# A change to a kernel

A Trainium2 kernel in raw Bass. Each change is traced through the code before it is run; then its result is given, and at the end why.

## The inputs

From the reference program:

~~~python
kernel_name = 'mk_cond_seq_d4_seqx_r8_e91cf3'
~~~

The reference program's inputs, by name, type and shape:

~~~text
x: float32 [32, 128, 128]
itok_B_6_14: int32 [32]
condB_dt: float32 [32]
itok_B_34_63: int32 [32]
fside_Bx16xSxS_0: float32 [32, 16, 128, 128]
itok_B_0_15: int32 [32]
mask_Bx1xSxS_bk0: bool [32, 1, 128, 128]
L0_cond_ln_g: float32 [128]
L0_cond_ln_b: float32 [128]
L0_cond_subj_emb: float32 [32, 64]
L0_cond_hyp_w1: float32 [64, 128]
L0_cond_hyp_b1: float32 [128]
L0_cond_hyp_w2: float32 [128, 128]
L0_cond_hyp_b2: float32 [128]
L0_cond_sty_w1: float32 [128, 64]
L0_cond_sty_b1: float32 [64]
L0_cond_sty_w2: float32 [64, 256]
L0_cond_sty_b2: float32 [256]
L0_cond_router_w: float32 [128, 8]
L0_cond_exp_w1: float32 [8, 128, 512]
L0_cond_exp_b1: float32 [8, 512]
L0_cond_exp_w2: float32 [8, 512, 128]
L0_cond_exp_b2: float32 [8, 128]
L1_cond_A_grid: float32 [2, 128, 128]
L1_cond_B_grid: float32 [3, 128, 128]
L2_cond_W_ada: float32 [128, 256]
L2_cond_b_ada: float32 [256]
L2_cond_Wq: float32 [128, 128]
L2_cond_bq: float32 [128]
L2_cond_Wk: float32 [128, 128]
L2_cond_bk: float32 [128]
L2_cond_Wv: float32 [128, 128]
L2_cond_bv: float32 [128]
L2_cond_Wo: float32 [128, 128]
L2_cond_bo: float32 [128]
L2_cond_W1: float32 [128, 512]
L2_cond_b1: float32 [512]
L2_cond_W2: float32 [512, 128]
L2_cond_b2: float32 [128]
L2_cond_g2: float32 [128]
L2_cond_beta2: float32 [128]
L3_cond_down_W: float32 [32, 128]
L3_cond_down_b: float32 [32]
L3_cond_up_W: float32 [128, 32]
L3_cond_up_b: float32 [128]
L3_cond_expert_W: float32 [16, 32, 32]
L3_cond_expert_b: float32 [16, 32]
L3_cond_domain_emb: float32 [16, 32]
L3_cond_ln_gamma: float32 [128]
L3_cond_ln_beta: float32 [128]
~~~

## The kernel

This version passes the check below. Parts that the changes do not touch are left out, as marked.

~~~python
import math
from contextlib import ExitStack
import numpy as np
import concourse.bass as bass
from concourse import mybir
ALU = mybir.AluOpType
ACT = mybir.ActivationFunctionType
F32 = mybir.dt.float32
BF16 = mybir.dt.bfloat16
I32 = mybir.dt.int32
U32 = mybir.dt.uint32
U8 = mybir.dt.uint8
AX_X = mybir.AxisListType.X
B, S, D = 32, 128, 128
G = 4
NG = B // G
N = G * S
E, FF = 8, 512
FC = FF // 128
H, HD = 16, 8
HQ = 4
A, ED = 32, 16
# ... lines 23 to 30 left out
for _name, _width in (("ln_g", 1), ("ln_b", 1), ("hyp_b1", 1), ("hyp_b2", 1), ("sty_b1", 1), ("gamma_b", 1),
                      ("beta_b", 1), ("scale_b", 1), ("shift_b", 1), ("bq", 1), ("bk", 1), ("bo", 1), ("g2", 1),
                      ("beta2", 1), ("down_b", 1), ("ff_b1", FC), ("exp_b1", E * FC), ("head", H), ("freq", 1),
# ... lines 34 to 37 left out
for _name, _width in (("ident", 128), ("gradT", 128), ("ngradT", 128), ("hgrad2T", 128), ("A0", 128), ("B0", 128),
                      ("A1T", 128), ("B1T", 128), ("B2T", 128), ("subj", SE), ("hyp_w1", SH), ("hyp_w2", SH),
                      ("sty_w1", SH // 2), ("sty_w2", 2 * D), ("W_ada", 2 * D), ("router", E), ("Wq", D), ("Wk", D),
                      ("Wv", D), ("Wo", D), ("W1", FF), ("W2", FC * D), ("downT", A), ("upT", D), ("expert_b", A),
                      ("domain_emb", A), ("exp_b2", D)):
# ... lines 43 to 45 left out
class Signal:
    def __init__(self, sem, per, ahead=1):
        self.sem, self.per, self.ahead = sem, per, ahead
    def need(self, eng, g, k):
        value = g * self.per + (k + self.ahead)
        if not (isinstance(value, int) and value <= self.ahead):
            eng.wait_ge(self.sem, value)
def build(nc, t, out):
    with ExitStack() as ctx:
        def sb(name, shape, dt=F32):
            return ctx.enter_context(nc.sbuf_tensor(name, shape, dt))
        def sem(name):
            return ctx.enter_context(nc.semaphore(name))
        banks = [ctx.enter_context(nc.psum_tensor(f"bank{i}", [128, 512], F32)) for i in range(8)]
        def bank4(i):
# ... lines 61 to 70 stand in the diff
        dt_row = sb("dt_row", [128, B])
        mask_u8 = sb("mask_u8", [128, B, S], U8)
        ident_bf = sb("ident_bf", [128, 128], BF16)
        minus_half = sb("minus_half", [128, G])
        expert_T = sb("expert_T", [A, ED, A])
        def col(name, k=0):
            c = COLS[name][0] + k
            return cols[:, c:c + 1]
        def mat(name, k=None, p=128):
            c, w = MATS[name]
            if k is not None:
                c, w = c + 128 * k, 128
            return mats[0:p, c:c + w]
# ... lines 84 to 96 left out
        onehot_ed = sb("onehot_ed", [A, ED, B])
        onehot_v = sb("onehot_v", [ED, B])
        invalid = sb("invalid", [A, B])
        wsel = sb("wsel", [A, B, A])
        wtmp = sb("wtmp", [A, B, A])
        esel = sb("esel", [A, B])
        st0 = sb("st0", [128, G, 6])
        mv0 = sb("mv0", [128, G, 2])
        ve0 = sb("ve0", [128, G])
        rs0 = sb("rs0", [128, G])
        xn0 = sb("xn0", [128, G, D])
        hT = sb("hT", [128, G, S])
        st1 = sb("st1", [128, G, 6])
        mv1 = sb("mv1", [128, G, 2])
        ve1 = sb("ve1", [128, G])
        rs1 = sb("rs1", [128, G])
        amp = sb("amp", [128, G])
        off = sb("off", [128, G])
        hs = sb("hs", [128, G, S])
        lg = sb("lg", [128, G, E])
        top = sb("top", [128, G, 8])
        topi = sb("topi", [128, G, 8], U32)
        sel = sb("sel", [128, 2, G, E])
        lge = sb("lge", [128, G, E])
        gate = sb("gate", [128, G, E])
# ... lines 122 to 130 stand in the diff
        a1fT = sb("a1fT", [128, G, S])
        b1fT = sb("b1fT", [128, G, S])
        b2fT = sb("b2fT", [128, G, S])
        mix = sb("mix", [128, G, D])
        f1 = sb("f1", [128, G, D])
# ... lines 136 to 141 left out
        xn2 = sb("xn2", [128, G, D])
        xT = sb("xT", [128, G, S])
        xbT = sb("xbT", [128, G, S])
        qT = sb("qT", [128, G, S])
        kT = sb("kT", [128, G, S])
        v0 = sb("v0", [128, G, D])
# ... lines 148 to 153 stand in the diff
        cxT = sb("cxT", [128, G, S])
        x2 = sb("x2", [128, G, D])
        x2b = sb("x2b", [128, G, D])
# ... lines 157 to 160 left out
        xn3 = sb("xn3", [128, G, D])
        h2T = sb("h2T", [128, N])
        x3 = sb("x3", [128, G, D])
        x3T = sb("x3T", [128, N])
        hd = sb("hd", [A, G, S])
# ... lines 166 to 188 stand in the diff
        def signals(owner, per, names, ahead=1):
            for n in names.split():
                sig[n] = Signal(sem(n), per, ahead)
                owned.setdefault(owner, []).append(sig[n])
        signals("dve", 1, "a_var a_xn a_var1 a_hs a_lg a_lge a_gate a_gateT a_b2x")
        signals("pool", 1, "a_rstd a_rstd1")
        signals("act", 1, "a_hT a_exp")
# ... lines 196 to 201 stand in the diff
        signals("pool", 1, "b_vh b_a0f b_b0f b_xbT b_rstd2 b_rstd3 b_x2b b_rstd4 b_xg b_xo")
        signals("act", 1, "b_f0 b_kT b_x2 b_h2T b_x3T b_hd")
# ... lines 204 to 213 stand in the diff
        signals("dve", 1, "a_st0 a_mv0 a_st1 a_mv1 a_amp a_off a_offs")
        signals("dve", 1, "b_f1r b_st2 b_mv2 b_st3 b_mv3 b_st4 b_mv4")
        signals("dve", G, "c_rec", ahead=3)
        def need(eng, name, g, k=1):
            sig[name].need(eng, g, k)
        def did(ins, name):
            ins.then_inc(sig[name].sem, 1)
        def start(eng, owner):
            for s in owned[owner]:
                eng.sem_inc(s.sem, s.ahead)
        def pipeline(eng, passes):
            for i in (-1, 0, 1):
                passes(i, att=i >= 0, prev=i >= 1, tail=False, pre=True)
            with eng.Fori(2, NG - 1) as i:
                passes(i, att=True, prev=True, tail=True, pre=True)
            for i in (NG - 1, NG, NG + 1):
                passes(i, att=i < NG, prev=i <= NG, tail=True, pre=False)
        QB = H // HQ
# ... lines 232 to 235 left out
        def _(sync):
            sync.dma_start(cols[:, :], t["cols"]).then_inc(in_small, 16)
            sync.dma_start(mats[:, :], t["mats"]).then_inc(in_small, 16)
            sync.dma_start(ids[:, :, :].rearrange("p a b -> p (a b)"), t["ids"].partition_broadcast(128)).then_inc(in_small, 16)
# ... lines 240 to 252 stand in the diff
                need(sync, "b_xo", g)
                sync.dma_start(out[G * g:G * g + G].rearrange("b s d -> s b d"), xo[:, :, :]).then_inc(out_done, 16)
# ... lines 255 to 262 stand in the diff
            sync.wait_ge(out_done, 16 * (NG + 1))
        @block.gpsimd
        def _(pool):
# ... lines 266 to 268 left out
            pool.memset(h3[:, :, :], 1.0).then_inc(once["pool_const"], 1)
            pool.wait_ge(once["pool_const"], 3)
# ... lines 271 to 276 stand in the diff
                return onehot_ed[:, e, :].unsqueeze(2).to_broadcast([A, B, A])
            def ew(e):
                return expert_T[:, e, :].unsqueeze(1).to_broadcast([A, B, A])
            pool.tensor_tensor(wsel[:, :, :], ew(0), oh(0), ALU.mult).then_inc(pool_chain, 1)
            n = 1
            for e in range(1, ED):
# ... lines 283 to 285 left out
                pool.tensor_tensor(wsel[:, :, :], wsel[:, :, :], wtmp[:, :, :], ALU.add).then_inc(pool_chain, 1)
                n += 2
            pool.wait_ge(pool_chain, n)
            pool.tensor_tensor(wtmp[:, :, :], mats[0:A, 0:A].unsqueeze(1).to_broadcast([A, B, A]),
# ... lines 290 to 298 stand in the diff
                    need(pool, "b_mix", i)
                    did(pool.tensor_tensor(a0f[:, :, :], f0[:, :, :], mat("A0").unsqueeze(1).to_broadcast([128, G, D]), ALU.mult), "b_a0f")
                    need(pool, "b_df", i)
                    did(pool.tensor_tensor(b0f[:, :, :], f0[:, :, :], mat("B0").unsqueeze(1).to_broadcast([128, G, D]), ALU.mult), "b_b0f")
                if att:
                    subtract(i, 0)
                    need(pool, "b_v", i)
                    need(pool, "c_ctx_mm", i, 0)
                    for b in range(G):
                        last = pool.tensor_tensor(vh[:, b, :, 0:HD], v0[:, b, :].rearrange("p (h d) -> p h d", h=H),
                                                  rows[:, 0, :].rearrange("p (h d) -> p h d", h=H), ALU.add)
                    did(last, "b_vh")
                if pre:
                    rstd(i + 1, "b_var2", ve2, rs2, "b_rstd2")
                if prev:
                    rstd(i - 1, "b_var3", ve3, rs3, "b_rstd3")
                if att:
                    need(pool, "b_xT", i)
                    need(pool, "b_x2_mm", i, 0)
                    did(pool.tensor_tensor(xbT[:, :, :], xT[:, :, :], col("bo").unsqueeze(2).to_broadcast([128, G, S]), ALU.add), "b_xbT")
                if prev:
                    need(pool, "b_x3", i - 2)
                    did(pool.tensor_tensor(x2b[:, :, :], x2[:, :, :], rows[:, 1, :].unsqueeze(1).to_broadcast([128, G, D]), ALU.add), "b_x2b")
                if att:
                    subtract(i, 1)
                    subtract(i, 2)
# ... lines 325 to 335 left out
            def subtract(i, b):
# ... lines 337 to 341 left out
        def _(dve):
# ... lines 343 to 350 left out
            dve.tensor_copy(ident_bf[:, :], mat("ident"))
# ... lines 352 to 364 left out
            dve.tensor_scalar(invalid[:, :], valid[0:A, :], -1.0, 1.0, ALU.mult, ALU.add).then_inc(once["onehot_ed"], 1)
# ... lines 366 to 373 left out
            chain(dve.scalar_tensor_tensor(ang[:, 0, :], ang[:, 1, :], -PI_MID, ang[:, 2, :], ALU.mult, ALU.add))
            chain(dve.scalar_tensor_tensor(ang[:, 2, :], ang[:, 1, :], -PI_LO, ang[:, 0, :], ALU.mult, ALU.add))
            chain(dve.tensor_scalar(ang[:, 3, :], col("turn").to_broadcast([128, B]), TWO_PI, None, ALU.mult))
            chain(dve.tensor_tensor(ang[:, 3, :], ang[:, 3, :], ang[:, 2, :], ALU.add))
# ... lines 378 to 381 left out
            dve.tensor_scalar(hyp1T[:, :], banks[1][:, 0:B], col("hyp_b1"), 0.0, ALU.add, ALU.max).then_inc(once["hyp1T"], 1)
            dve.wait_ge(once["hyp2"], 1)
            dve.tensor_scalar(hyp2T[:, :], banks[2][:, 0:B], col("hyp_b2"), None, ALU.add).then_inc(once["hyp2T"], 1)
            dve.wait_ge(once["sty1"], 1)
            dve.tensor_scalar(sty1T[:, :], banks[3][0:SH // 2, 0:B], col("sty_b1")[0:SH // 2], 0.0, ALU.add, ALU.max).then_inc(once["sty1T"], 1)
            dve.wait_ge(once["sty2"], 1)
            chain(dve.tensor_scalar(gamT[:, :], banks[4][:, 0:B], col("gamma_b"), None, ALU.add))
            dve.tensor_scalar(betT[:, :], banks[4][:, B:2 * B], col("beta_b"), None, ALU.add)
            chain(dve.tensor_scalar(sp[:, 1, :], gamT[:, :], -1.0, None, ALU.mult))
            dve.tensor_tensor(sp[:, 1, :], gamT[:, :], sp[:, 1, :], ALU.max).then_inc(once["gam_abs"], 1)
            chain(dve.tensor_scalar(sp[:, 0, :], gamT[:, :], 0.0, 1e-8, ALU.max, ALU.add))
            dve.wait_ge(once["gam_ln"], 1)
            chain(dve.tensor_tensor(gamT[:, :], sp[:, 0, :], sp[:, 3, :], ALU.add))
            dve.wait_ge(once["silu_e"], 1)
            chain(dve.tensor_scalar(ang[:, 5, :], ang[:, 5, :], 1.0, None, ALU.add))
            chain(dve.reciprocal(ang[:, 5, :], ang[:, 5, :]))
            dve.tensor_tensor(ang[:, 4, :], ang[:, 4, :], ang[:, 5, :], ALU.mult).then_inc(once["silu"], 1)
            dve.wait_ge(once["ada"], 1)
            dve.tensor_scalar(scaleT[:, :], banks[5][:, 0:B], col("scale_b"), 1.0, ALU.add, ALU.add)
# ... lines 401 to 408 stand in the diff
                linked += 1
                did(ins, name)
                need(dve, name, g, linked)
            def moments(srcs, st, mv, ve, eps, g, signal_stats, signal_means, ready):
                for b, src in enumerate(srcs):
                    last = dve.bn_stats(st[:, b, :], src)
                did(last, signal_stats)
                need(dve, signal_stats, g)
                dve.nop(nofuse=True)
                for b in range(G):
                    last = dve.bn_aggr(mv[:, b, :], st[:, b, :])
# ... lines 420 to 439 stand in the diff
                did(dve.tensor_tensor(off[:, :], mv1[:, :, 0], amp[:, :], ALU.mult), "a_off")
            def style(g):
                need(dve, "a_off", g)
                did(dve.tensor_tensor(off[:, :], grp(betT, g), off[:, :], ALU.subtract), "a_offs")
                need(dve, "a_offs", g)
                need(dve, "a_hid_mm", g, 0)
# ... lines 446 to 451 stand in the diff
                need(dve, "a_lg", g)
                dve.nop(nofuse=True)
                for b in range(G):
                    last = dve.max(top[:, b, :], lg[:, b, :])
                link(last, "vec_a", g)
                did(dve.tensor_tensor(lge[:, :, :], lg[:, :, :], top[:, :, 0:1].to_broadcast([128, G, E]), ALU.subtract), "a_lge")
# ... lines 458 to 463 stand in the diff
                                             topi[:, :, k:k + 1].to_broadcast([128, G, E]), ALU.is_equal)
                link(last, "vec_a", g)
                link(dve.tensor_tensor(sel[:, 0, :, :], sel[:, 0, :, :], sel[:, 1, :, :], ALU.add), "vec_a", g)
                need(dve, "a_exp", g)
                link(dve.tensor_tensor(sel[:, 1, :, :], sel[:, 0, :, :], lge[:, :, :], ALU.mult), "vec_a", g)
                link(dve.tensor_reduce(gsum[:, :], sel[:, 1, :, :], AX_X, ALU.add), "vec_a", g)
                link(dve.reciprocal(grec[:, :], gsum[:, :]), "vec_a", g)
                did(dve.tensor_tensor(gate[:, :, :], sel[:, 1, :, :], grec[:, :].unsqueeze(2).to_broadcast([128, G, E]), ALU.mult), "a_gate")
            def layer0(g, more):
                nonlocal linked
                linked = 0
# ... lines 475 to 480 stand in the diff
                    if e == 2:
                        need(dve, "a_b2", g)
                        need(dve, "a_y", g, e)
                        did(dve.tensor_tensor(grp(xall, g), bank4(7), grp(xall, g), ALU.add), "a_b2x")
                        need(dve, "a_b2x", g)
                    need(dve, "a_y_mm", g, e + 1)
                    if e:
                        need(dve, "a_y", g, e)
                    for b in range(G):
# ... lines 490 to 517 stand in the diff
                need(dve, "c_ctx_mm", i, b + 1)
                pv = banks[6][:, 0:H * (HD + 1)].rearrange("p (h d) -> p h d", h=H)
                did(dve.reciprocal(rec[:, :], pv[:, :, HD]), "c_rec")
                need(dve, "c_rec", i, b + 1)
                need(dve, "c_cxT_mm", i, b)
                did(dve.tensor_tensor(cx[:, :, :], pv[:, :, 0:HD], rec[:, :].unsqueeze(2).to_broadcast([128, H, HD]), ALU.mult), "c_cx")
            def passes(i, att, prev, tail, pre):
                if att:
                    scores(i, 0)
                if tail:
                    need(dve, "b_rstd4", i - 2)
                    need(dve, "b_xg", i - 3)
                    for b in range(G):
                        last = dve.tensor_scalar(xn4[:, b, :], x4[:, b, :], mv4[:, b, 0:1], rs4[:, b:b + 1], ALU.subtract, ALU.mult)
                    did(last, "b_xn4")
                if pre:
# ... lines 534 to 537 left out
                    for dst, grid in ((b2fT, "B2T"), (a1fT, "A1T"), (b1fT, "B1T")):
                        last = dve.tensor_tensor(dst[:, :, :], bank4(7), mat(grid).unsqueeze(1).to_broadcast([128, G, S]), ALU.mult)
# ... lines 540 to 542 left out
                    did(dve.tensor_tensor(mix[:, :, :], bank4(7), a0f[:, :, :], ALU.subtract), "b_mix")
                if prev:
# ... lines 545 to 584 left out
                    did(dve.tensor_scalar(mask_c[:, :, :], grp(mask_u8, i + 1), MASKED, None, ALU.mult), "b_mask")
# ... lines 586 to 592 left out
                if prev:
                    need(dve, "b_ff_mm", i - 1)
                    need(dve, "b_x2b", i - 1)
                    did(dve.tensor_tensor(x3[:, :, :], bank4(7), x2b[:, :, :], ALU.add), "b_x3")
                if att:
                    scores(i, 3)
                if pre:
                    need(dve, "b_v_mm", i + 1)
                    need(dve, "b_vh", i)
                    did(dve.tensor_copy(v0[:, :, :], bank4(7)), "b_v")
                if att:
                    context(i, 2)
                if prev:
                    dve.tensor_copy(wc[:, :, :], grp(wsel, i - 1))
                    did(dve.tensor_copy(ec[:, :], grp(esel, i - 1)), "b_wc")
                    need(dve, "b_exp_mm", i - 1)
                    need(dve, "b_wc", i - 1)
                    for b in range(G):
                        last = dve.tensor_scalar(h3[0:A, b, :], banks[7][0:A, b * S:(b + 1) * S], ec[:, b:b + 1], None, ALU.add)
                    did(last, "b_h3")
                    need(dve, "b_up_mm", i - 1)
                    did(dve.tensor_tensor(x4[:, :, :], bank4(7), x3[:, :, :], ALU.add), "b_x4")
                    need(dve, "b_x4", i - 1)
                    moments([x4[:, b, :] for b in range(G)], st4, mv4, ve4, 1e-5, i - 1, "b_st4", "b_mv4", "b_var4")
            pipeline(dve, passes)
        @block.scalar
# ... lines 619 to 624 stand in the diff
            act.activation(sp[:, 2, :], sp[:, 1, :], ACT.Exp, scale=-1.0).then_inc(once["gam_exp"], 1)
            act.wait_ge(once["gam_exp"], 1)
            act.activation(sp[:, 3, :], sp[:, 2, :], ACT.Ln, bias=1.0).then_inc(once["gam_ln"], 1)
            act.wait_ge(once["sin"], 1)
            act.activation(ang[:, 5, :], ang[:, 4, :], ACT.Exp, scale=-1.0).then_inc(once["silu_e"], 1)
            def transposed(g):
                need(act, "a_xnT", g)
                need(act, "a_hs", g, 0)
                did(act.activation(hT[:, :, :].rearrange("p b s -> p (b s)"), banks[0][:, :], ACT.Identity, bias=col("ln_b"), scale=col("ln_g")), "a_hT")
            def layer0(g, more):
                for i in range(E * FC):
                    e, c = divmod(i, FC)
                    if i == 2:
# ... lines 638 to 645 stand in the diff
            with act.Fori(0, NG - 1) as g:
                layer0(g, True)
            layer0(NG - 1, False)
            need(act, "a_y", NG, 0)
            def evacuate(i, b):
                for r in range(QB):
                    need(act, "c_pT_mm", i, b * QB + r + 1)
                    if r == 0:
                        need(act, "c_ctx_mm", i, b)
                    did(act.activation(pT[:, HQ * r:HQ * r + HQ, :], banks[4 + r % 2][:, :].rearrange("p (h q) -> p h q", h=HQ), ACT.Copy), "c_pT")
            def context_T(i, b):
                need(act, "c_cxT_mm", i, b + 1)
                if b == 0:
                    need(act, "b_x2_mm", i, 0)
                did(act.activation(cxT[:, b, :], banks[6][:, 0:S], ACT.Copy), "c_cxT")
            def softmax(i, b):
                need(act, "c_sub", i, b + 1)
                did(act.activation(sc[:, b % 2, :, :], sc[:, b % 2, :, :], ACT.Exp), "c_exp")
            def passes(i, att, prev, tail, pre):
                if pre:
                    need(act, "b_f1", i)
                    need(act, "b_b0f", i)
                    did(act.activation(f0[:, :, :], grp(xall, i + 1), ACT.Copy), "b_f0")
                if prev:
                    evacuate(i - 1, 3)
                    context_T(i - 1, 3)
                if att:
# ... lines 673 to 700 left out
                if prev:
                    need(act, "b_x3T_mm", i - 1)
                    did(act.activation(x3T[:, :], banks[7][:, :], ACT.Copy), "b_x3T")
                if att:
                    context_T(i, 2)
                    softmax(i, 3)
                if prev:
                    need(act, "b_down_mm", i - 1)
                    did(act.activation(hd[:, :, :].rearrange("a b s -> a (b s)"), banks[7][0:A, :], ACT.Gelu, bias=col("down_b")[0:A]), "b_hd")
            pipeline(act, passes)
        @block.tensor
        def _(pe):
# ... lines 713 to 715 left out
            pe.matmul(banks[0][0:SE, 0:B], mat("subj", p=32), onehot[0:32, 0, :], start=True, stop=True).then_inc(once["se"], 1)
            pe.matmul(banks[6][0:A, 0:B], mat("expert_b", p=ED), onehot_v[:, :], start=True, stop=False)
            pe.matmul(banks[6][0:A, 0:B], mat("domain_emb", p=ED), onehot[0:ED, 1, :], start=False, stop=True).then_inc(once["esel"], 1)
            pe.wait_ge(once["seT"], 1)
            pe.matmul(banks[1][:, 0:B], mat("hyp_w1", p=SE), seT[:, :], start=True, stop=True).then_inc(once["hyp1"], 1)
            pe.wait_ge(once["hyp1T"], 1)
            pe.matmul(banks[2][:, 0:B], mat("hyp_w2"), hyp1T[:, :], start=True, stop=True).then_inc(once["hyp2"], 1)
            pe.wait_ge(once["hyp2T"], 1)
            pe.matmul(banks[3][0:SH // 2, 0:B], mat("sty_w1"), hyp2T[:, :], start=True, stop=True).then_inc(once["sty1"], 1)
            pe.wait_ge(once["sty1T"], 1)
            for k in range(2):
                last = pe.matmul(banks[4][:, B * k:B * k + B], mat("sty_w2", k, p=SH // 2), sty1T[:, :], start=True, stop=True)
            last.then_inc(once["sty2"], 1)
            pe.wait_ge(once["silu"], 1)
# ... lines 730 to 739 stand in the diff
                for b in range(G):
                    last = pe.transpose(bank4(0)[:, b, :], xn0[:, b, :], mat("ident"))
                did(last, "a_xnT")
            def layer0(g, more):
# ... lines 744 to 755 stand in the diff
                    if e + 1 < E:
                        for c in range(FC):
                            first(FC * (e + 1) + c)
                    if e == 1:
                        need(pe, "a_gate", g)
                        need(pe, "a_gateT", g, 0)
                        for b in range(G):
                            last = pe.transpose(banks[2][0:E, b * S:(b + 1) * S], gate[:, b, :], mat("ident"))
                        did(last, "a_gT")
                    if e == 2:
                        need(pe, "a_gateT", g)
                        need(pe, "a_b2x", g, 0)
# ... lines 768 to 805 stand in the diff
                if b == 0:
                    need(pe, "b_vh", i)
                for h in range(H):
                    last = pe.matmul(banks[6][:, h * (HD + 1):(h + 1) * (HD + 1)], pT[:, h, :], vh[:, b, h, :], start=True, stop=True)
                did(last, "c_ctx_mm")
            def context_T(i, b):
                need(pe, "c_cx", i, b + 1)
                did(pe.transpose(banks[6][:, 0:S], cx[:, :, :].rearrange("p h d -> p (h d)"), mat("ident")), "c_cxT_mm")
            def turned(src, name):
                for b in range(G):
                    last = pe.transpose(bank4(7)[:, b, :], src[:, b, :], mat("ident"))
# ... lines 817 to 831 stand in the diff
                        last = pe.matmul(bank4(7)[:, b, :], b2fT[:, b, :], mat("gradT"), start=True, stop=True)
                    did(last, "b_t1")
                if prev:
                    values(i - 1, 3)
                if pre:
                    need(pe, "b_b0f", i + 1)
                    need(pe, "b_mix", i + 1)
                    pe.matmul(banks[7][:, :], mat("hgrad2T"), b0f[:, :, :].rearrange("p b d -> p (b d)"), start=True, stop=False, skip_group_check=True)
                    for b in range(G):
                        pe.matmul(bank4(7)[:, b, :], a1fT[:, b, :], mat("ngradT"), start=False, stop=False, skip_group_check=True)
                        pe.matmul(bank4(7)[:, b, :], b1fT[:, b, :], mat("hgrad2T"), start=False, stop=False, skip_group_check=True)
                    did(pe.matmul(banks[7][:, :], mat("gradT"), mix[:, :, :].rearrange("p b d -> p (b d)"), start=False, stop=True, skip_group_check=True), "b_df")
                if prev:
# ... lines 845 to 847 left out
                    if pre:
# ... lines 849 to 851 left out
                    for b in range(G):
                        pe.matmul(bank4(7)[:, b, :], cxT[:, b, :], mat("Wo"), start=True, stop=False)
# ... lines 854 to 861 stand in the diff
                    need(pe, "b_f1r", i + 1)
                    turned(xn2, "b_xn2T")
                if att:
                    values(i, 0)
                if prev:
                    need(pe, "b_xn3", i - 1)
                    if pre:
                        need(pe, "b_xT", i + 1)
                    turned(xn3, "b_xn3T")
# ... lines 871 to 883 stand in the diff
                if att:
                    values(i, 1)
                if prev:
                    need(pe, "b_h2T", i - 1)
                    if pre:
                        need(pe, "b_kT", i + 1)
                    for c in range(FC):
                        need(pe, "b_hid2", i - 1, c)
                        did(pe.matmul(banks[7][:, :], mat("W1", c), h2T[:, :], start=True, stop=True), "b_ff1_mm")
                        if att and c == 0:
                            context_T(i, 1)
                    need(pe, "b_hid2", i - 1, FC)
                    for b in range(G):
                        for c in range(FC):
                            last = pe.matmul(bank4(7)[:, b, :], hid2[:, c, b * S:(b + 1) * S], mat("W2", c), start=(c == 0), stop=(c == FC - 1))
                    did(last, "b_ff_mm")
                elif att:
                    context_T(i, 1)
                if pre:
                    need(pe, "b_kT", i + 1)
                    need(pe, "b_x3", i - 1)
# ... lines 905 to 912 stand in the diff
                        need(pe, "b_v", i + 1)
                    turned(x3, "b_x3T_mm")
                if att:
                    values(i, 2)
                if prev:
                    need(pe, "b_x3T", i - 1)
# ... lines 919 to 926 stand in the diff
                    pe.nop(nofuse=True)
                    for b in range(G):
                        last = pe.matmul(banks[7][0:A, b * S:(b + 1) * S], wc[:, b, :], hd[:, b, :], start=True, stop=True)
                    did(last, "b_exp_mm")
                    need(pe, "b_h3", i - 1)
                    for b in range(G):
                        last = pe.matmul(bank4(7)[:, b, :], h3[:, b, :], mat("upT", p=A + 1), start=True, stop=True)
                    did(last, "b_up_mm")
            pipeline(pe, passes)
def kernel(**inputs):
# ... lines 937 to 948 left out
    half = D // 2
    freq = np.exp(np.arange(half, dtype=np.float32) * np.float32(-math.log(10000.0) / (half - 1)))
    head = (np.arange(128)[:, None] // HD == np.arange(H)[None, :]).astype(np.float32)
# ... lines 952 to 991 left out
~~~

## The check

Each version is built for the chip and then run in the instruction-level simulator with its race detector on. The run must end, and the outputs must be finite and agree with the reference within bounds. A version can fail by a data race, a semaphore race, a deadlock, NaN or inf, wrong values, a read of memory that it has not written, or a refusal by the build. The simulator fills memory that was never written with NaN and refuses most reads of bytes that still belong to an earlier tile.

## Change 1, to the kernel above

~~~diff
--- before.py
+++ after.py
@@ -61,10 +61,11 @@
             return banks[i][:, :].rearrange("p (b n) -> p b n", b=G)
         cols = sb("cols", [128, NCOL])
         mats = sb("mats", [128, NMAT])
-        moe_w = sb("moe_w", [128, 2 * E * FF])
-        w1 = moe_w[:, 0:E * FF].rearrange("p (e f) -> p e f", e=E)
-        w2 = moe_w[:, E * FF:].rearrange("p (e c d) -> p e c d", e=E, c=FC)
-        kh = moe_w[:, 0:H * N].rearrange("p (h b s) -> p h b s", h=H, b=G)
+        moe_w = sb("moe_w", [128, 4 * E * FF], BF16)
+        parts = moe_w[:, :].rearrange("p (k n) -> p k n", k=4)
+        w1_hi, w1_lo = (parts[:, k, :].rearrange("p (e f) -> p e f", e=E) for k in (0, 1))
+        w2_hi, w2_lo = (parts[:, k, :].rearrange("p (e c d) -> p e c d", e=E, c=FC) for k in (2, 3))
+        kh = moe_w[:, :].bitcast(F32).rearrange("p (h b s) -> p h b s", h=H, b=G)
         xall = sb("xall", [128, B, D])
         rows = sb("rows", [128, 4, D])
         ids = sb("ids", [128, 3, B], I32)
@@ -122,9 +123,12 @@
         gsum = sb("gsum", [128, G])
         grec = sb("grec", [128, G])
         gateT = sb("gateT", [E, G, S])
-        hid = sb("hid", [128, 2, FC, N])
-        hid2 = hid[:, 0, :, :]
-        pT = hid[:, 1, :, :].rearrange("p c (h q) -> p (c h) q", q=S)
+        hs_hi = sb("hs_hi", [128, N], BF16)
+        hs_lo = sb("hs_lo", [128, N], BF16)
+        hid = sb("hid", [128, 2, 2, FC, N], BF16)
+        hid2 = hid[:, 0, :, :, :].rearrange("p e c n -> p (e c n)").bitcast(F32).rearrange("p (c n) -> p c n", c=FC)
+        pT = hid[:, 1, :, :, :].rearrange("p e c n -> p (e c n)").bitcast(F32).rearrange("p (h q) -> p h q", h=H)
+        ring = sb("ring", [128, 4, N])
         f0 = sb("f0", [128, G, D])
         a0f = sb("a0f", [128, G, D])
         b0f = sb("b0f", [128, G, D])
@@ -148,6 +152,8 @@
         vh = sb("vh", [128, G, H, HD + 1])
         bias = sb("bias", [128, 2, H, S])
         sc = sb("sc", [128, 2, H, S])
+        w1_in = sc[:, :, :, :].rearrange("p a h s -> p (a h s)")
+        w2_in = bias[:, :, :, :].rearrange("p a h s -> p (a h s)")
         mx = sb("mx", [128, 2, H])
         rec = sb("rec", [128, H])
         cx = sb("cx", [128, H, HD])
@@ -166,23 +172,23 @@
         wc = sb("wc", [A, G, A])
         ec = sb("ec", [A, G])
         h3 = sb("h3", [A + 1, G, S])
-        x4 = sb("x4", [128, G, D])
+        x4 = ring[:, 0, :].rearrange("p (b d) -> p b d", b=G)
         st4 = sb("st4", [128, G, 6])
         mv4 = sb("mv4", [128, G, 2])
         ve4 = sb("ve4", [128, G])
         rs4 = sb("rs4", [128, G])
-        xn4 = sb("xn4", [128, G, D])
-        xg = sb("xg", [128, G, D])
-        xo = sb("xo", [128, G, D])
+        xn4 = ring[:, 1, :].rearrange("p (b d) -> p b d", b=G)
+        xg = ring[:, 2, :].rearrange("p (b d) -> p b d", b=G)
+        xo = ring[:, 3, :].rearrange("p (b d) -> p b d", b=G)
         mask_c = sb("mask_c", [128, G, S], BF16)
         in_small, in_w1, in_w2, in_mask = sem("in_small"), sem("in_w1"), sem("in_w2"), sem("in_mask")
-        in_x = [sem(f"in_x{g}") for g in range(NG)]
+        in_x = [sem(f"in_x{k}") for k in range(2)]
         out_done = sem("out_done")
         in_bias = [sem(f"in_bias{i}") for i in range(2)]
         once = {n: sem("s_" + n) for n in (
             "ids", "pool_const", "onehot", "se", "seT", "hyp1", "hyp1T", "hyp2", "hyp2T", "sty1", "sty1T", "sty2",
             "gam_raw", "gam_exp", "gam_abs", "gam_ln", "gamT", "ang", "sin", "silu_e", "silu", "ada", "adaT", "consts",
-            "esel", "eselT", "wsel", "sty_copied", "onehot_ed")}
+            "esel", "w1_hi", "w1_lo", "w2_hi", "w2_lo", "wsel", "sty_copied", "onehot_ed")}
         dve_chain = sem("dve_chain")
         pool_chain = sem("pool_chain")
         sig, owned = {}, {}
@@ -196,6 +202,9 @@
         signals("pe", 1, "a_xnT a_logit a_gT a_b2")
         signals("pe", E * FC, "a_hid_mm", ahead=2)
         signals("act", E * FC, "a_hid", ahead=2)
+        signals("dve", E * FC, "a_hi", ahead=2)
+        signals("pool", E * FC, "a_lo", ahead=4)
+        signals("dve", 1, "a_hs_hi a_hs_lo")
         signals("pe", E, "a_y_mm", ahead=2)
         signals("dve", E, "a_y", ahead=2)
         signals("dve", 1, "b_prodT b_mix b_f1 b_var2 b_xn2 b_xT b_qT b_kh b_v b_var3 b_xn3 b_x3 b_dtc b_wc b_mask b_h3 b_x4 b_var4 b_xn4")
@@ -204,10 +213,12 @@
         signals("pe", 1, "b_f0T b_t1 b_df b_xn2T b_q_mm b_k_mm b_v_mm b_x2_mm b_xn3T b_ff_mm b_x3T_mm b_down_mm b_exp_mm b_up_mm")
         signals("pe", FC, "b_ff1_mm")
         signals("act", FC, "b_hid2")
-        signals("dve", G, "c_sc c_mx c_cx", ahead=3)
+        signals("dve", G, "c_mx c_cx", ahead=3)
+        signals("dve", G * (H // HQ), "c_sc", ahead=4)
         signals("pool", G, "c_sub", ahead=3)
         signals("act", G, "c_exp c_cxT", ahead=3)
-        signals("pe", G, "c_s_mm c_ctx_mm c_cxT_mm", ahead=3)
+        signals("pe", G, "c_ctx_mm c_cxT_mm", ahead=3)
+        signals("pe", G * (H // HQ), "c_s_mm", ahead=4)
         signals("pe", G * (H // HQ), "c_pT_mm", ahead=4)
         signals("act", G * (H // HQ), "c_pT", ahead=4)
         signals("dve", VEC_A, "vec_a")
@@ -240,13 +251,10 @@
             sync.dma_start(dt_row[:, :], t["dt"].partition_broadcast(128)).then_inc(in_small, 16)
             sync.dma_start(rows[:, :, :].rearrange("p a b -> p (a b)"), t["rows"].partition_broadcast(128)).then_inc(in_small, 16)
             sync.dma_start(expert_T[:, :, :], t["expert_T"]).then_inc(in_small, 16)
-            for g in range(NG):
-                sync.dma_start(xall[:, G * g:G * g + G, :],
-                               t["x"][G * g:G * g + G].rearrange("b s d -> s b d")).then_inc(in_x[g], 16)
-                if g == 0:
-                    sync.dma_start(w1[:, :, :], t["w1"].rearrange("e d f -> d e f")).then_inc(in_w1, 16)
-                    sync.dma_start(w2[:, :, :, :].rearrange("p e c d -> p (e c) d"),
-                                   t["w2"].rearrange("e (c p) d -> p (e c) d", p=128)).then_inc(in_w2, 16)
+            sync.dma_start(xall[:, 0:G, :], t["x"][0:G].rearrange("b s d -> s b d")).then_inc(in_x[0], 16)
+            sync.dma_start(w1_in.rearrange("p (e f) -> p e f", e=E), t["w1"].rearrange("e d f -> d e f")).then_inc(in_w1, 16)
+            sync.dma_start(w2_in.rearrange("p (e d) -> p e d", d=D), t["w2"].rearrange("e (c p) d -> p (e c) d", p=128)).then_inc(in_w2, 16)
+            sync.dma_start(xall[:, G:B, :], t["x"][G:B].rearrange("b s d -> s b d")).then_inc(in_x[1], 16)
             sync.sem_inc(out_done, 16)
             sync.dma_start(mask_u8[:, :, :], t["mask"].rearrange("b o q k -> q (b o) k")).then_inc(in_mask, 16)
             def store(g):
@@ -255,8 +263,11 @@
             for i in range(B):
                 if i % G == 1 and i // G >= 3:
                     store(i // G - 3)
+                if i == 0:
+                    sync.wait_ge(once["w2_hi"], 1)
+                    sync.wait_ge(once["w2_lo"], 1)
                 if i >= 2:
-                    need(sync, "c_sc", 0, i - 1)
+                    need(sync, "c_sc", 0, QB * (i - 1))
                 sync.dma_start(bias[:, i % 2, :, :], t["bias"][i].rearrange("h q k -> q h k")).then_inc(in_bias[i % 2], 16)
             for g in range(NG - 3, NG):
                 store(g)
@@ -271,6 +282,23 @@
             def rstd(g, var, ve, rs, out_sig):
                 need(pool, var, g)
                 did(pool.tensor_tensor(rs[:, :], ve[:, :], minus_half[:, :], ALU.pow), out_sig)
+            rstd(0, "a_var", ve0, rs0, "a_rstd")
+            pool.wait_ge(once["w2_hi"], 1)
+            pool.tensor_tensor(parts[:, 3, :], w2_in, parts[:, 2, :], ALU.subtract).then_inc(once["w2_lo"], 1)
+            rstd(0, "a_var1", ve1, rs1, "a_rstd1")
+            def layer0(g, more):
+                for i in range(E * FC):
+                    e, c = divmod(i, FC)
+                    need(pool, "a_hi", g, i + 1)
+                    need(pool, "a_y_mm", g, e - 1)
+                    did(pool.tensor_tensor(hid[:, 1, e % 2, c, :], ring[:, i % 4, :], hid[:, 0, e % 2, c, :], ALU.subtract), "a_lo")
+                    if more and i == FC * 3 - 1:
+                        rstd(g + 1, "a_var", ve0, rs0, "a_rstd")
+                    if more and i == FC * 5 - 1:
+                        rstd(g + 1, "a_var1", ve1, rs1, "a_rstd1")
+            with pool.Fori(0, NG - 1) as g:
+                layer0(g, True)
+            layer0(NG - 1, False)
             pool.wait_ge(once["onehot_ed"], 1)
             pool.wait_ge(in_small, 16 * 6)
             def oh(e):
@@ -290,9 +318,6 @@
                                invalid[:, :].unsqueeze(2).to_broadcast([A, B, A]), ALU.mult).then_inc(pool_chain, 1)
             pool.wait_ge(pool_chain, n + 1)
             pool.tensor_tensor(wsel[:, :, :], wsel[:, :, :], wtmp[:, :, :], ALU.add).then_inc(once["wsel"], 1)
-            with pool.Fori(0, NG) as g:
-                rstd(g, "a_var", ve0, rs0, "a_rstd")
-                rstd(g, "a_var1", ve1, rs1, "a_rstd1")
             def passes(i, att, prev, tail, pre):
                 if pre:
                     need(pool, "b_f0", i + 1)
@@ -401,8 +426,6 @@
             dve.tensor_scalar(shiftT[:, :], banks[5][:, B:2 * B], col("shift_b"), None, ALU.add)
             dve.wait_ge(once["esel"], 1)
             chain(dve.tensor_copy(esel[:, :], banks[6][0:A, 0:B]))
-            dve.wait_ge(in_mask, 16)
-            dve.sem_inc(once["consts"], 1)
             linked = 0
             def link(ins, name, g):
                 nonlocal linked
@@ -420,20 +443,20 @@
                 did(last, signal_means)
                 need(dve, signal_means, g)
                 did(dve.tensor_scalar(ve[:, :], mv[:, :, 1], eps, None, ALU.add), ready)
-            for g in range(NG):
-                dve.wait_ge(in_x[g], 16)
             def x_of(g, b):
                 return xall[:, bass.ds(g * G + b, 1), :].rearrange("p o d -> p (o d)")
+            def feature_moments(g):
+                moments([x_of(g, b) for b in range(G)], st0, mv0, ve0, 1e-5, g, "a_st0", "a_mv0", "a_var")
             def norm_features(g):
-                moments([x_of(g, b) for b in range(G)], st0, mv0, ve0, 1e-5, g, "a_st0", "a_mv0", "a_var")
                 need(dve, "a_xnT", g, 0)
                 need(dve, "a_rstd", g)
                 for b in range(G):
                     last = dve.tensor_scalar(xn0[:, b, :], x_of(g, b), mv0[:, b, 0:1], rs0[:, b:b + 1], ALU.subtract, ALU.mult)
                 did(last, "a_xn")
-            def norm_positions(g):
+            def position_moments(g):
                 need(dve, "a_hT", g)
                 moments([hT[:, b, :] for b in range(G)], st1, mv1, ve1, 1e-8, g, "a_st1", "a_mv1", "a_var1")
+            def norm_positions(g):
                 need(dve, "a_rstd1", g)
                 did(dve.tensor_tensor(amp[:, :], rs1[:, :], grp(gamT, g), ALU.mult), "a_amp")
                 need(dve, "a_amp", g)
@@ -446,6 +469,17 @@
                 for b in range(G):
                     last = dve.tensor_scalar(hs[:, b, :], hT[:, b, :], amp[:, b:b + 1], off[:, b:b + 1], ALU.mult, ALU.add)
                 did(last, "a_hs")
+                need(dve, "a_hs", g)
+                did(dve.tensor_copy(hs_hi[:, :], hs[:, :, :].rearrange("p b s -> p (b s)")), "a_hs_hi")
+                need(dve, "a_hs_hi", g)
+                did(dve.tensor_tensor(hs_lo[:, :], hs[:, :, :].rearrange("p b s -> p (b s)"), hs_hi[:, :], ALU.subtract), "a_hs_lo")
+            def high_parts(g, e):
+                for c in range(FC):
+                    i = FC * e + c
+                    need(dve, "a_hid", g, i + 1)
+                    if c == 0:
+                        need(dve, "a_y_mm", g, e - 1)
+                    did(dve.tensor_copy(hid[:, 0, e % 2, c, :], ring[:, i % 4, :]), "a_hi")
             def gates(g):
                 need(dve, "a_logit", g)
                 did(dve.tensor_copy(lg[:, :, :], banks[1][:, 0:G * E].rearrange("p (b e) -> p b e", b=G)), "a_lg")
@@ -458,6 +492,7 @@
                 for b in range(G):
                     last = dve.max_index(topi[:, b, :], top[:, b, :], lg[:, b, :])
                 link(last, "vec_a", g)
+                high_parts(g, 0)
                 c0 = COLS["count"][0]
                 for k in range(2):
                     last = dve.tensor_tensor(sel[:, k, :, :], cols[:, c0:c0 + E].unsqueeze(1).to_broadcast([128, G, E]),
@@ -475,6 +510,8 @@
                 gates(g)
                 need(dve, "a_gate", g)
                 for e in range(E):
+                    if e + 1 < E:
+                        high_parts(g, e + 1)
                     if e == 1:
                         need(dve, "a_gT", g)
                         did(dve.tensor_copy(gateT[:, :, :], banks[2][0:E, :].rearrange("e (b s) -> e b s", b=G)), "a_gateT")
@@ -490,28 +527,38 @@
                         last = dve.scalar_tensor_tensor(x_of(g, b), bank4(5 + e % 2)[:, b, :], gate[:, b, e:e + 1], x_of(g, b),
                                                         ALU.mult, ALU.add)
                     did(last, "a_y")
+                    if more and e == 1:
+                        feature_moments(g + 1)
                     if more and e == 2:
                         norm_features(g + 1)
+                    if more and e == 3:
+                        position_moments(g + 1)
                     if more and e == 4:
                         norm_positions(g + 1)
-                    if more and e == 5:
+                    if more and e == 6:
                         style(g + 1)
+            dve.wait_ge(in_x[0], 16)
+            feature_moments(0)
             norm_features(0)
+            dve.wait_ge(once["w1_hi"], 1)
+            dve.tensor_tensor(parts[:, 1, :], w1_in, parts[:, 0, :], ALU.subtract).then_inc(once["w1_lo"], 1)
+            position_moments(0)
             norm_positions(0)
             style(0)
+            dve.wait_ge(in_x[1], 16)
+            dve.wait_ge(in_mask, 16)
             with dve.Fori(0, NG - 1) as g:
                 layer0(g, True)
             layer0(NG - 1, False)
             assert linked == VEC_A, linked
             def scores(i, b):
-                need(dve, "c_s_mm", i, b + 1)
                 dve.wait_ge(in_bias[b % 2], (i * (G // 2) + (b // 2 + 1)) * 16)
                 need(dve, "c_pT_mm", i, (b - 1) * QB)
                 for r in range(QB):
-                    last = dve.tensor_tensor(sc[:, b % 2, HQ * r:HQ * r + HQ, :], banks[r][:, :].rearrange("p (h k) -> p h k", h=HQ),
-                                             bias[:, b % 2, HQ * r:HQ * r + HQ, :], ALU.add)
-                did(last, "c_sc")
-                need(dve, "c_sc", i, b + 1)
+                    need(dve, "c_s_mm", i, QB * b + r + 1)
+                    did(dve.tensor_tensor(sc[:, b % 2, HQ * r:HQ * r + HQ, :], banks[r][:, :].rearrange("p (h k) -> p h k", h=HQ),
+                                          bias[:, b % 2, HQ * r:HQ * r + HQ, :], ALU.add), "c_sc")
+                need(dve, "c_sc", i, QB * (b + 1))
                 need(dve, "c_sub", i, b - 1)
                 did(dve.tensor_reduce(mx[:, b % 2, :], sc[:, b % 2, :, :], AX_X, ALU.max), "c_mx")
             def context(i, b):
@@ -619,6 +666,10 @@
         def _(act):
             start(act, "act")
             act.wait_ge(in_small, 16 * 6)
+            act.wait_ge(in_w1, 16)
+            act.activation(parts[:, 0, :], w1_in, ACT.Copy).then_inc(once["w1_hi"], 1)
+            act.wait_ge(in_w2, 16)
+            act.activation(parts[:, 2, :], w2_in, ACT.Copy).then_inc(once["w2_hi"], 1)
             act.wait_ge(once["ang"], 1)
             act.activation(ang[:, 4, :], ang[:, 3, :], ACT.Sin).then_inc(once["sin"], 1)
             act.wait_ge(once["gam_abs"], 1)
@@ -638,8 +689,8 @@
                         need(act, "a_lge", g)
                         did(act.activation(lge[:, :, :], lge[:, :, :], ACT.Exp), "a_exp")
                     need(act, "a_hid_mm", g, i + 1)
-                    need(act, "a_y_mm", g, e - 1)
-                    did(act.activation(hid[:, e % 2, c, :], banks[3 + i % 2][:, :], ACT.Relu, bias=col("exp_b1", i)), "a_hid")
+                    need(act, "a_lo", g, i - 3)
+                    did(act.activation(ring[:, i % 4, :], banks[3 + i % 2][:, :], ACT.Relu, bias=col("exp_b1", i)), "a_hid")
                     if more and i == FC * 5 - 1:
                         transposed(g + 1)
             transposed(0)
@@ -730,10 +781,6 @@
             for k in range(2):
                 last = pe.matmul(banks[5][:, B * k:B * k + B], mat("W_ada", k), ang[:, 4, :], start=True, stop=True)
             last.then_inc(once["ada"], 1)
-            pe.wait_ge(once["consts"], 1)
-            pe.wait_ge(in_w1, 16)
-            pe.wait_ge(in_w2, 16)
-            hs_all = hs[:, :, :].rearrange("p b s -> p (b s)")
             def transposes(g):
                 need(pe, "a_xn", g)
                 need(pe, "a_hT", g, 0)
@@ -744,12 +791,16 @@
                 def first(i):
                     e, c = divmod(i, FC)
                     need(pe, "a_hid", g, i - 1)
-                    did(pe.matmul(banks[3 + i % 2][:, :], w1[:, e, 128 * c:128 * c + 128], hs_all, start=True, stop=True), "a_hid_mm")
+                    at = slice(128 * c, 128 * c + 128)
+                    pe.matmul(banks[3 + i % 2][:, :], w1_hi[:, e, at], hs_hi[:, :], start=True, stop=False)
+                    pe.matmul(banks[3 + i % 2][:, :], w1_hi[:, e, at], hs_lo[:, :], start=False, stop=False)
+                    did(pe.matmul(banks[3 + i % 2][:, :], w1_lo[:, e, at], hs_hi[:, :], start=False, stop=True), "a_hid_mm")
                 need(pe, "a_hs", g)
                 need(pe, "a_lg", g, 0)
                 for b in range(G):
                     last = pe.matmul(banks[1][:, b * E:(b + 1) * E], hs[:, b, :], mat("router"), start=True, stop=True)
                 did(last, "a_logit")
+                need(pe, "a_hs_lo", g)
                 for c in range(FC):
                     first(c)
                 for e in range(E):
@@ -768,38 +819,40 @@
                         for b in range(G):
                             last = pe.matmul(bank4(7)[:, b, :], gateT[:, b, :], mat("exp_b2", p=E), start=True, stop=True)
                         did(last, "a_b2")
-                    need(pe, "a_hid", g, FC * (e + 1))
+                    need(pe, "a_lo", g, FC * (e + 1))
                     need(pe, "a_y", g, e - 1)
                     for b in range(G):
                         for c in range(FC):
-                            last = pe.matmul(bank4(5 + e % 2)[:, b, :], hid[:, e % 2, c, b * S:(b + 1) * S], w2[:, e, c, :],
-                                             start=(c == 0), stop=(c == FC - 1))
+                            part = [hid[:, k, e % 2, c, b * S:(b + 1) * S] for k in range(2)]
+                            pe.matmul(bank4(5 + e % 2)[:, b, :], part[0], w2_hi[:, e, c, :], start=(c == 0), stop=False)
+                            pe.matmul(bank4(5 + e % 2)[:, b, :], part[0], w2_lo[:, e, c, :], start=False, stop=False)
+                            last = pe.matmul(bank4(5 + e % 2)[:, b, :], part[1], w2_hi[:, e, c, :], start=False, stop=(c == FC - 1))
                     did(last, "a_y_mm")
                     if more and e == 3:
                         transposes(g + 1)
             transposes(0)
+            for part in ("w1_hi", "w1_lo", "w2_hi", "w2_lo"):
+                pe.wait_ge(once[part], 1)
             with pe.Fori(0, NG - 1) as g:
                 layer0(g, True)
             layer0(NG - 1, False)
             need(pe, "a_y", NG, 0)
-            def scores(i, b):
-                if b == 0:
+            def scores(i, b, r):
+                if b == 0 and r == 0:
                     need(pe, "b_qT", i)
                     need(pe, "b_kh", i)
                     need(pe, "b_mask", i)
-                need(pe, "c_sc", i, b)
-                for r in range(QB):
-                    quad = banks[r][:, :].rearrange("p (h k) -> p h k", h=HQ)
-                    pe.matmul(quad, ident_bf[:, :], mask_c[:, b, :].unsqueeze(1).to_broadcast([128, HQ, S]), start=True, stop=False)
-                    last = pe.matmul(quad, qT[:, b, :], kh[:, HQ * r:HQ * r + HQ, b, :], start=False, stop=True)
-                did(last, "c_s_mm")
-            def probs_T(i, b):
-                need(pe, "c_exp", i, b + 1)
-                for r in range(QB):
-                    need(pe, "c_pT", i, b * QB + r - 1)
-                    for h in range(HQ):
-                        last = pe.transpose(banks[4 + r % 2][:, h * S:(h + 1) * S], sc[:, b % 2, HQ * r + h, :], mat("ident"))
-                    did(last, "c_pT_mm")
+                need(pe, "c_sc", i, (b - 1) * QB + r + 1)
+                quad = banks[r][:, :].rearrange("p (h k) -> p h k", h=HQ)
+                pe.matmul(quad, ident_bf[:, :], mask_c[:, b, :].unsqueeze(1).to_broadcast([128, HQ, S]), start=True, stop=False)
+                did(pe.matmul(quad, qT[:, b, :], kh[:, HQ * r:HQ * r + HQ, b, :], start=False, stop=True), "c_s_mm")
+            def probs_T(i, b, r):
+                if r == 0:
+                    need(pe, "c_exp", i, b + 1)
+                need(pe, "c_pT", i, b * QB + r - 1)
+                for h in range(HQ):
+                    last = pe.transpose(banks[4 + r % 2][:, h * S:(h + 1) * S], sc[:, b % 2, HQ * r + h, :], mat("ident"))
+                did(last, "c_pT_mm")
             def values(i, b):
                 need(pe, "c_pT", i, (b + 1) * QB)
                 need(pe, "c_cxT", i, b)
@@ -817,15 +870,16 @@
                 did(last, name)
             x_flat = xT[:, :, :].rearrange("p b s -> p (b s)")
             def passes(i, att, prev, tail, pre):
-                if att:
-                    scores(i, 1)
+                for r in range(QB):
+                    if prev:
+                        probs_T(i - 1, 3, r)
+                    if att:
+                        scores(i, 1, r)
                 if pre:
                     need(pe, "b_v", i)
                     need(pe, "b_x4", i - 2)
                     need(pe, "b_f0", i + 1)
                     turned(f0, "b_f0T")
-                if prev:
-                    probs_T(i - 1, 3)
                 if pre:
                     need(pe, "b_prodT", i + 1)
                     for b in range(G):
@@ -854,8 +908,9 @@
                         last = pe.matmul(bank4(7)[:, b, :], xbT[:, b, :], mat("ident"), start=False, stop=True)
                     did(last, "b_x2_mm")
                 if att:
-                    scores(i, 2)
-                    probs_T(i, 0)
+                    for r in range(QB):
+                        probs_T(i, 0, r)
+                        scores(i, 2, r)
                 if pre:
                     need(pe, "b_xn2", i + 1)
                     need(pe, "b_x2", i - 1)
@@ -871,13 +926,13 @@
                 if att:
                     context_T(i, 0)
                 if att:
-                    scores(i, 3)
+                    for r in range(QB):
+                        probs_T(i, 1, r)
+                        scores(i, 3, r)
                 if pre:
                     need(pe, "b_xT", i + 1)
                     need(pe, "b_h2T", i - 1)
                     did(pe.matmul(banks[7][:, :], mat("Wq"), x_flat, start=True, stop=True), "b_q_mm")
-                if att:
-                    probs_T(i, 1)
                 if pre:
                     need(pe, "b_qT", i + 1)
                     did(pe.matmul(banks[7][:, :], mat("Wk"), x_flat, start=True, stop=True), "b_k_mm")
@@ -905,8 +960,11 @@
                     for b in range(G):
                         last = pe.matmul(bank4(7)[:, b, :], xT[:, b, :], mat("Wv"), start=True, stop=True)
                     did(last, "b_v_mm")
-                if att:
-                    probs_T(i, 2)
+                for r in range(QB):
+                    if att:
+                        probs_T(i, 2, r)
+                    if pre:
+                        scores(i + 1, 0, r)
                 if prev:
                     need(pe, "b_x3", i - 1)
                     if pre:
@@ -919,8 +977,6 @@
                     did(pe.matmul(banks[7][0:A, :], mat("downT"), x3T[:, :], start=True, stop=True), "b_down_mm")
                 if att:
                     context_T(i, 2)
-                if pre:
-                    scores(i + 1, 0)
                 if prev:
                     need(pe, "b_hd", i - 1)
                     need(pe, "b_wc", i - 1)
~~~

### Trace

1. The diff in order.
   - `moe_w` becomes four bf16 planes, with `kh` a bitcast over all of it. `hid` becomes bf16 hi/lo planes, with `hid2` and `pT` as bitcasts. `hs_hi`, `hs_lo` and `ring` are new.
   - `w1_in` aliases `sc` and `w2_in` aliases `bias`. `x4`, `xn4`, `xg`, `xo` become ring slots 0 to 3.
   - `in_x` shrinks to 2. `once` gains four weight signals. `a_hi`, `a_lo`, `a_hs_hi`, `a_hs_lo` are new. `c_sc` and `c_s_mm` go to 16 per group, ahead 4.
   - Sync: the later `x` loads merged into one, a wait before bias 0, and `QB * (i - 1)`.
   - Pool: `w2_lo`, the lo parts, and `rstd` inside `layer0`; the `wsel` work moves later.
   - DVE: the `consts` increment goes, moments are split, `high_parts` and `w1_lo` are added, scores run per quarter.
   - ACT: `w1_hi`, `w2_hi`, and relu into the ring.
   - PE: three-term bf16 matmuls, and `probs_T` and `scores` interleaved per `r`.

2. Shapes. `moe_w`: 16384 bf16 = 32768 B, as before; the F32 bitcast gives 8192 = 16·4·128. `hid`: 16384 B as before; each half is 4096 bf16 = 2048 F32 = 4·512 = 16·128. `ring` is 8192 B in place of four 2048 B tiles. Growth is 2048 B. `sc` and `bias` hold 4096 floats each, exactly E·FF and E·FC·D. Semaphores: -6 +3 +4, a net of one.

3. Staging. Could bias 0 overwrite `w2_in` early? Sync waits `w2_hi` (ACT has read it) and `w2_lo` (Pool has read it), which covers both halves. Pool's read of `w2_in` follows `w2_hi`, which ACT raises after `in_w2`. `sc` is first rewritten in DVE `scores(0,0)`, after `c_s_mm`, and PE had waited for `w1_hi` and `w1_lo` before that.

4. `consts` is gone: what did it order? It covered DVE's reads of banks 4, 5, 6 and the write of `ident_bf`. PE `layer0(0)` begins with `need(pe, "a_hs", g)`, raised by DVE after `chain(... esel ...)`. Bank 0 is rewritten only after `a_xn`, and PE had already waited for `seT`. Ordered.

5. Prologue cycle? DVE `a_var` -> Pool `a_rstd` -> DVE `a_xn` -> PE `a_xnT` -> ACT `a_hT` -> DVE `a_var1` -> Pool `a_rstd1`, with Pool's `w2_hi` wait depending only on ACT and DMA. ACT's two weight copies depend only on loads. PE waits for `w1_lo` after `transposes(0)`, and DVE raises it after `a_xn`. No cycle.

6. Ring reuse. ACT waits `a_lo` count i-3: at i=4 that is 1, so slot 0 has been read by Pool, and by DVE since `a_lo` follows `a_hi`. At i=0 of a later g the value is 32g+1: initial 4 plus 32g-3, so slot 0 (old i=28) is free.

7. `hid` reuse. DVE and Pool wait `a_y_mm` count e-1: at e=2, 1, meaning e=0 was consumed; at e=0, 8g-1, meaning the old e=6 was consumed. DVE overwriting a hi part that Pool still reads: the y matmul itself waited on `a_lo`. Closed.

8. `layer0` progress, first trip. PE issues `first(0..3)`. ACT does i=0 and 1, then at i=2 needs `a_lge`, which DVE raises before `high_parts(g, 0)`. So `a_hid` 4 arrives, `a_hi` 4 and `a_lo` 4 follow, and DVE then takes `a_exp`. PE e=0: `first(7)` needs `a_hid` 6, which needs `a_lo` 2. DVE e=0 `high_parts(1)` needs `a_hid` 8, fed by `first(4..7)`. DVE e=1 needs `a_hid` 12; PE issues `first(8..11)` before the gate transposes. `linked` is untouched by `high_parts`.

9. Next group's statistics. Pool pauses after i=11 for `a_var(g+1)`. DVE gives it at the end of e=1, needing only y_mm(1), which needs `a_lo` 8: reachable. `norm_features` at e=2 feeds PE's transposes at e=3, then ACT after i=19, then DVE `position_moments` at e=3. ACT i=19 needs `a_lo` 17, which needs `a_hi` 17, given at the start of DVE e=3, and y_mm(2). Pool after i=19 needs only `a_hi` 20. `style` at e=6 needs all 32 `a_hid_mm`; `high_parts(g, 7)` at that trip's start already implied `a_hid` 32. The same wait protects `hs_hi` and `hs_lo`. The last group skips these.

10. Numerics and groups. PE adds hi·hi, hi·lo and lo·hi in fp32; the dropped lo·lo term is about 2^-16 relative or smaller. The router stays fp32 on `hs`. In banks 5 and 6 each `b` group opens with `start` at c=0, term 0 only, and finishes before the next `b`, so clearing the bank's written bits harms nothing. Operands are SBUF, and Pool touches no PSUM.

11. Phase boundary. `ring` slots and `hid` halves are rewritten after PE's final y matmuls, which had waited on `a_lo` and so on ACT, DVE and Pool. `wsel` now comes after Pool's `layer0`. DVE's `wc` copy follows its wait on `b_x2b`, which Pool raises later in its program. Whether a hidden prologue line waits on `wsel` cannot be seen.

12. Scores counts. Sync at i=2 waits count 4: batch 0's four quarters. PE for bank r waits (b-1)·4+r+1, exactly the previous batch's read of that bank. For b=0 this is -3+r, which is 1+r with ahead 4, skipped in group 0. DVE waits 4b+r+1. Hidden lines that use `c_s_mm` or `c_sc` with the old count cannot be seen. `qT` and `kh` are rewritten after `b_q_mm` and `b_k_mm`, which PE still issues after `scores(i, 3)`; the Trainium skill's TensorE page says matmuls complete in program order.

13. Interleaving cycle? Pass start: `probs_T(i-1,3,2)` needs `c_pT` 13 from ACT's `evacuate(i-1,3)`, preceded only by f0, whose waits come from pass i-1. `scores(i,1,r)` needs DVE `scores(i,0)`, the first item of its pass. Middle: `probs_T(i,1)` moves before `b_q_mm`. It needs ACT `evacuate(i,1)` and `values(i,0)`; the latter is already issued, and the old order placed it before `b_k_mm`, so ACT has no k wait ahead of it. DVE `scores(i,2)` was already required before `b_q_mm`.

14. Pass end: `scores(i+1,0,r)` moves before `b_x3T_mm` and needs `b_mask`, `b_kh`, and DVE `scores(i,3)`. DVE reaches that after x3, needing `b_ff_mm`, already issued, and `c_pT_mm(i, 8)`, done. DVE's `b_v_mm` wait follows `scores(i, 3)`. No cycle shows. Passes -1, NG and NG+1 skip by `att`/`pre` consistently.

15. Weighing. No fault was followed to a failure. The riskiest new access is Pool's read of `hid[:, 0]` and `ring` beside DVE and ACT rewrites, closed by `need(act, "a_lo", g, i - 3)` and PE's `need(pe, "a_lo", g, FC * (e + 1))`. The remaining risk is an unseen wait using an old count, or a cycle through the hidden lines. The forecast is a pass.

Verdict before the run: it passes the check (chance of passing: 82 in 100).

### Result

The version passed the check.

## Why change 1 passed

A near version failed with a data race:

~~~text
RaceCondition: Single-core race (core 0)
READ(mask_u8) without proper synchronization with prior op WRITE(mask_u8) that updates in_mask to 16, but this READ only waited on in_mask >= 0. The prior op is SDMA packets on HWDGE queue of SP (qSPDynamicHW) engines 0,1,2,3,4,5,6,7,8,9,10,11,12,13,14,15 (#9 on engine 0).
Prior Instruction I-63 :  SP DMACopy out=[dt.uint8@mask_u8_set:[[4096, 128], [128, 32], [1, 128]]] in=[dt.uint8@in_mask_set:[[128, 128], [16384, 32], [1, 128]]] queue=qSPDynamicHW mode=Copy oob_is_err=True cce_op=AluOpType.bypass single_packet=False ant_dge_precooked=True  update:S[in_mask]+=16
[cut]
~~~

From that version to this one:

~~~diff
--- before.py
+++ after.py
@@ -547,4 +547,5 @@
             style(0)
             dve.wait_ge(in_x[1], 16)
+            dve.wait_ge(in_mask, 16)
             with dve.Fori(0, NG - 1) as g:
                 layer0(g, True)
~~~

The easiest place to break was the removed DVE block. It held `dve.sem_inc(once["consts"], 1)` and also `dve.wait_ge(in_mask, 16)`. The mask is loaded by SP with `sync.dma_start(mask_u8[:, :, :], ...).then_inc(in_mask, 16)`. DVE later reads it in `did(dve.tensor_scalar(mask_c[:, :, :], grp(mask_u8, i + 1), MASKED, None, ALU.mult), "b_mask")`. The change puts the wait back further down, after `dve.wait_ge(in_x[1], 16)` and before the first `layer0`, so it still precedes every printed read of `mask_u8`.

The near version differs only by that line. Its message says the read "only waited on in_mask >= 0" and names the writer, I-63, the SP copy into `mask_u8`. The reader is cut off and is likely the `mask_c` instruction.

The deciding rule is in the message: a read needs proper synchronization with the write, such as a wait on the semaphore that the write updates, by its own engine or through a later signal of an engine that has made that wait. The Trainium skill's DMA page adds that only the full count of 16 means all the data has landed. The wait on `in_x[1]` cannot stand in for it, because the load behind it is another DMA, issued before the mask load, and its completion says nothing of a later one. In the kernel before the change, the same wait stood just above the `consts` increment.

On a chip. No chip run of this version is shown, and a pass in the simulator leaves that open.

The trace in hindsight. The forecast was right, but no step reached the decisive line. Step 1 lists only "the `consts` increment goes", and step 4 asks what `consts` ordered without listing the `in_mask` wait removed beside it or finding its new place.

Step 9 has false counts. "ACT i=19 needs `a_lo` 17, which needs `a_hi` 17": i - 3 is 16, and `a_hi` 16 comes from `high_parts(g, 3)` at the start of DVE's e=2, which waits for `a_y_mm` count 2, so for y_mm(1) and not y_mm(2). "needing only y_mm(1)": `high_parts(g, 2)` and `a_gT` also precede that point. "needs only `a_hi` 20": Pool also waits for `a_y_mm` count 3. The order still closes.

Steps 11 to 14 lean partly on left-out lines. The pass settles, for the simulator, their doubts about hidden waits, old counts and cycles.

When a change removes a block that raises a "ready" semaphore, list each DMA wait in that block and find where the reading engine now waits, on that semaphore or on a signal raised behind such a wait, before its first read of that buffer; a wait on an earlier load's semaphore does not cover it.
